# Adaptive layer norm block: per-token head attention and mixed LoRA feed-forward layer

A Trainium2 kernel in raw Bass, and a series of changes to it. Each change is traced through the code, then its result is given.

Each engine runs its own instruction stream: the sync engine loads and stores, the tensor engine does transposes and matmuls into PSUM, and the scalar, vector and GpSimd engines do the copies, layer norms, softmax and scaling. `bank_plan` lists every use of a PSUM bank in the order in which the tensor engine completes them, and use number `u` takes bank `u % BANKS`. The last matmul or transpose of a use increments `psum_written`, and the first reader of a use waits for `written(stage, i)`, which is the use number plus one. The reader that finishes with the bank increments `act_emptied` or `dve_emptied`, and `take` waits for that count of the use eight places earlier. Further semaphores order the SBUF regions, many of which are reused at the same offset by several tensors.

## The inputs

The reference program's inputs, by name, type and shape:

~~~text
L0_attn_hidden_states: float32 [1, 1024, 512]
L0_attn_wq: float32 [512, 512]
L0_attn_bq: float32 [512]
L0_attn_wk: float32 [512, 512]
L0_attn_bk: float32 [512]
L0_attn_wv: float32 [512, 512]
L0_attn_bv: float32 [512]
L0_attn_wl: float32 [512, 512]
L0_attn_bl: float32 [512]
L0_ffn_gate: float32 [8, 16]
L0_ffn_kernel: float32 [512, 512]
L0_ffn_bias: float32 [512]
L0_ffn_lora_A: float32 [16, 32, 512]
L0_ffn_lora_B: float32 [16, 512, 32]
L0_ffn_lora_A_shared: float32 [32, 512]
L0_ffn_lora_B_shared: float32 [512, 32]
L0_c: float32 [1, 512]
L0_wmod: float32 [512, 3072]
~~~

## The kernel

This version passes the check below.

~~~python
from contextlib import ExitStack
import concourse.bass as bass
from concourse import mybir
F32 = mybir.dt.float32
F32R = mybir.dt.float32r
ALU = mybir.AluOpType
ACT = mybir.ActivationFunctionType
AX_X = mybir.AxisListType.X
AX_XY = mybir.AxisListType.XY
P = 128
BANKS = 8
BANK = 512
EPS = 1e-5
V_FIRST = 3
GATE_FLOOR = 0.25
def bank_plan(NB, IC, NHG, NS):
    last = NS - 1
    uses = [("h_t", i, "a") for i in range(IC)]
    uses += [("mod_attn", 0, "v")]
    uses += [("wq_t", i, "v") for i in range(IC)]
    uses += [("h_t", IC + i, "a") for i in range(IC)]
    uses += [("q", i, "a") for i in range(IC)]
    uses += [("wk_t", i, "v") for i in range(IC)]
    uses += [("q", IC + i, "a") for i in range(IC)]
    uses += [("wv_t", i, "v") for i in range(IC)]
    uses += [("k", i, "a") for i in range(2)]
    uses += [("mod_ffn", 0, "v"), ("gate_attn", 0, "v"), ("gate_ffn", 0, "v")]
    uses += [("k", i, "a") for i in range(2, 2 * IC)]
    uses += [("v", i, "a") for i in range(V_FIRST)]
    for s in range(NS):
        uses += [("scores", s, "a")]
        if s % 2 and s // 2 + V_FIRST < 2 * IC:
            uses += [("v", s // 2 + V_FIRST, "a")]
    uses += [("as_t", 0, "a"), ("bs_t", 0, "a")]
    uses += [("b_t", i, "a") for i in range(IC)]
    uses += [("a_eff", i, "a") for i in range(IC // 2)]
    uses += [("ctx", s, "v") for s in range(NS)]
    uses += [("ctx_t", i, "v") for i in range(NHG // 2)]
    uses += [("b_eff", 0, "a")]
    uses += [("ctx_t", i, "v") for i in range(NHG // 2, NHG)]
    uses += [("h2_t", 0, "a"), ("h2_t", 1, "a"), ("b_eff", 1, "a")]
    for j in range(NB):
        if 0 < j < NB - 1:
            uses += [("h2_t", j + 1, "a")]
        uses += [("ax", j, "a"), ("out", j, "v")]
    return uses
def adaln_block(nc, x, wq, bq, wk, bk, wv, bv, gate, kern, bias, lora_a, lora_b, lora_as, lora_bs, cond, wmod, out):
    tokens, hid = x.shape[1], x.shape[2]
    lora_n, rank = lora_a.shape[0], lora_a.shape[1]
    D = 16
    H = hid // D
    NB = tokens // P
    IC = hid // P
    HALF = 2
    SLOT = NB // HALF
    NHG = H // 4
    GB = BANK // (HALF * H)
    NS = P // GB
    NCH = NS // 2
    CH = 2 * BANK
    RCH = CH // H
    SCALE = float(D) ** -0.5
    W = IC * hid
    NBH = NB // 2
    KERN_AT = NS // 2 - 2
    assert NB == 8 and IC == 4 and H == 32 and gate.shape[0] == NB and lora_n * rank == hid and rank == 32
    NG = P // rank
    uses = bank_plan(NB, IC, NHG, NS)
    use_no = {(s, i): u for u, (s, i, _) in enumerate(uses)}
    with ExitStack() as ctx:
        def sb(name, cols):
            return ctx.enter_context(nc.sbuf_tensor(name, [P, cols], F32))
        def sem(name):
            return ctx.enter_context(nc.semaphore(name))
        KB = 1024
        area = -(-nc.sbuf_base // 32) * 32
        sb("area", 192 * KB // 4)
        def at(name, kb, cols, dt=F32):
            return nc.alloc_sbuf_tensor_at(name, [P, cols], dt, offset=area + kb * KB)[:]
        N = NB * hid
        x_r = at("x", 0, N)
        h_full = at("h_full", 16, N)
        wm_attn_r = at("wm_attn", 32, 2 * W)
        wq_nat_r = at("wq_nat", 48, W)
        diag = at("diag", 0, SLOT * H * P)
        h2_hi = at("h2_hi", 0, N, F32R)
        h2_lo = at("h2_lo", 16, N, F32R)
        q_r = at("q", 64, N)
        wk_nat_r = at("wk_nat", 80, W)
        wv_nat_r = at("wv_nat", 88, W)
        k2_r = at("k2", 64, HALF * H * P)
        p_t = at("p_t", 64, HALF * H * P)
        xn2_r = at("xn2", 64, N)
        h2_full = at("h2_full", 80, N)
        wm_rest_r = at("wm_rest", 96, 4 * W)
        k_r = at("k", 112, N)
        sreg = at("s", 96, HALF * H * P)
        b_cat_r = at("b_cat", 96, N)
        kern_nat = at("kern_nat", 112, W)
        b_raw_r = at("b_raw", 120, 2 * hid)
        wA_hi = at("wA_hi", 128, W, F32R)
        wA_lo = at("wA_lo", 136, W, F32R)
        b_t_r = at("b_t", 128, W)
        a_cat_r = at("a_cat", 136, IC * NB * 2 * rank)
        wk_hi = at("wk_hi", 144, W, F32R)
        wk_lo = at("wk_lo", 152, W, F32R)
        v_r = at("v", 144, N)
        xres = at("xres", 144, N)
        hT_hi = at("hT_hi", 160, N, F32R)
        hT_lo = at("hT_lo", 176, N, F32R)
        ctx_r = at("ctx_c", 160, N)
        la_nat_r = at("la_nat", 176, W)
        lb_nat_r = at("lb_nat", 184, W)
        kern_hi = at("kern_hi", 176, W, F32R)
        kern_lo = at("kern_lo", 184, W, F32R)
        gmix_r = sb("gmix", IC * NB // NG * P)
        b_col = sb("b_col", 3 * IC)
        ga_bc = sb("ga_bc", hid)
        gb_bc = sb("gb_bc", hid)
        bs_nat_r = sb("bs_nat", IC * rank)
        ident = sb("ident", P)
        ones = sb("ones", P)
        half_mask = sb("half_mask", HALF)
        d_mask = sb("d_mask", D)
        rank_mask = sb("rank_mask", rank)
        ga_col = sb("ga_col", H)
        gate_col = sb("gate_col", IC * NB)
        silu = sb("silu", 4 * IC)
        modc = sb("modc", 4 * IC)
        axT = sb("axT", 2 * P)
        stats = sb("stats", NB * 6)
        mv = sb("mv", NB * 2)
        std = sb("std", NB)
        rstd = sb("rstd", NB)
        rmax = sb("rmax", 2 * RCH)
        rsum = sb("rsum", 2 * RCH)
        rinv = sb("rinv", 2 * RCH)
        ps = ctx.enter_context(nc.psum_tensor("ps", [P, BANKS * BANK], F32))
        def chunked(reg):
            return reg.rearrange("p (c n) -> p c n", c=IC)
        x_v = xres.rearrange("p (j n) -> p j n", j=NB)
        x_hjd = xres.rearrange("p (j h d) -> p h j d", j=NB, d=D)
        xn_v = x_r.rearrange("p (j n) -> p j n", j=NB)
        xn2 = xn2_r.rearrange("p (j n) -> p j n", j=NB)
        wm_attn = chunked(wm_attn_r)
        wm_rest = chunked(wm_rest_r)
        wq_nat, wk_nat, wv_nat = chunked(wq_nat_r), chunked(wk_nat_r), chunked(wv_nat_r)
        sign_tmp = wm_rest[:, 1, 0:hid]
        q_c, k_c, v_c = (t.rearrange("p (c n) -> p c n", c=IC) for t in (q_r, k_r, v_r))
        k2_j = k2_r.rearrange("p (f n) -> p f n", f=HALF)
        diag_s = diag.rearrange("p (s n) -> p s n", s=SLOT)
        diag_g = diag.rearrange("p (m g) -> p m g", g=P)
        k2_g = k2_r.rearrange("p (n g) -> p n g", g=P)
        pT_g = p_t.rearrange("p (g n) -> p g n", g=P)
        s_rows = sreg.rearrange("p (c r t) -> p c r t", c=NCH, t=H)
        ctx_c = ctx_r.rearrange("p (h g) -> p h g", g=P)
        ctx_w = ctx_r.rearrange("p (h g) -> p g h", g=P)
        h2F = h2_full.rearrange("p (j c t) -> p j c t", j=NB, c=IC)
        gmix = gmix_r[:].rearrange("p (c n) -> p c n", c=IC)
        la_nat, lb_nat = chunked(la_nat_r), chunked(lb_nat_r)
        as_nat = ga_bc
        b_tail = ga_bc
        bs_nat = bs_nat_r[:].rearrange("p (c r) -> p c r", c=IC)
        b_t = chunked(b_t_r)
        a_cat = a_cat_r.rearrange("p (c b r) -> p c b r", c=IC, b=NB)
        b_cat = b_cat_r.rearrange("p (b o) -> p b o", b=NB)
        b_raw = b_raw_r.rearrange("p (q o) -> p q o", q=2)
        psum_written = sem("psum_written")
        dve_emptied = sem("dve_emptied")
        act_emptied = sem("act_emptied")
        dve_chain = sem("dve_chain")
        pool_chain = sem("pool_chain")
        cond_in = sem("cond_in")
        wm_attn_in = [sem(f"wm_attn_in{c}") for c in range(IC)]
        wm_rest_in = sem("wm_rest_in")
        x_in = [sem(f"x_in{j}") for j in range(NB)]
        wq_in = sem("wq_in")
        wk_in = sem("wk_in")
        wv_in = sem("wv_in")
        b_col_in = sem("b_col_in")
        gate_in = sem("gate_in")
        kern_in = sem("kern_in")
        la_in = sem("la_in")
        lb_in = sem("lb_in")
        lsh_in = sem("lsh_in")
        bias_in = sem("bias_in")
        q_diag_in = sem("q_diag_in")
        v_diag_in = sem("v_diag_in")
        k_half_in = sem("k_half_in")
        b_tail_in = sem("b_tail_in")
        b_eff_in = [sem(f"b_eff_in{i}") for i in range(2)]
        out_sent = sem("out_sent")
        ident_made = sem("ident_made")
        diag_zero = sem("diag_zero")
        k2_zero = sem("k2_zero")
        w_hi_made = sem("w_hi_made")
        h_hi_made = sem("h_hi_made")
        h_split = sem("h_split")
        h_split_end = sem("h_split_end")
        silu_ready = sem("silu_ready")
        mod_summed = sem("mod_summed")
        kern_hi_made = sem("kern_hi_made")
        kern_split = sem("kern_split")
        h2_hi_made = sem("h2_hi_made")
        h2_split = sem("h2_split")
        ones_row = sem("ones_row")
        ga_ready = sem("ga_ready")
        gates_ready = sem("gates_ready")
        x_again = sem("x_again")
        exp_c = sem("exp_c")
        var_ready = sem("var_ready")
        std_ready = sem("std_ready")
        xn_ready = sem("xn_ready")
        shifted = sem("shifted")
        exped = sem("exped")
        inv_ready = sem("inv_ready")
        normed = sem("normed")
        turned = sem("turned")
        ctx_gated = sem("ctx_gated")
        ctx_low = sem("ctx_low")
        gmix_made = sem("gmix_made")
        masks_made = sem("masks_made")
        kern_scaled = sem("kern_scaled")
        b_scaled = sem("b_scaled")
        tail_scaled = sem("tail_scaled")
        ones_made = sem("ones_made")
        def bank(stage, i):
            b = use_no[stage, i] % BANKS
            return ps[:, b * BANK:(b + 1) * BANK]
        def written(stage, i):
            return use_no[stage, i] + 1
        def emptied(stage, i):
            u = use_no[stage, i]
            who = uses[u][2]
            return (dve_emptied if who == "v" else act_emptied), sum(1 for w in uses[:u + 1] if w[2] == who)
        block = ctx.enter_context(nc.Block())
        @block.sync
        def _(sp):
            sp.dma_start(silu[:, 0:IC], cond[0].rearrange("(c p) -> p c", p=P),
                         allow_slow_non_contiguous=True).then_inc(cond_in, 16)
            wm = wmod.rearrange("(c p) n -> p c n", p=P)
            xr = x[0].rearrange("(j p) n -> p j n", p=P)
            for j in range(NBH):
                sp.dma_start(xn_v[:, j, :], xr[:, j, :]).then_inc(x_in[j], 16)
            for c in range(IC):
                sp.dma_start(wm_attn[:, c, :], wm[:, c, 0:2 * hid]).then_inc(wm_attn_in[c], 16)
            for c in range(IC):
                sp.dma_start(wq_nat[:, c, :],
                             wq.rearrange("(h c d) n -> c d h n", c=IC, d=D)[c]).then_inc(wq_in, 16)
            for j in range(NBH, NB):
                sp.dma_start(xn_v[:, j, :], xr[:, j, :]).then_inc(x_in[j], 16)
            for c in range(IC):
                sp.dma_start(wk_nat[:, c, :],
                             wk.rearrange("(h c d) n -> c d h n", c=IC, d=D)[c]).then_inc(wk_in, 16)
            for n, bias_row in enumerate((bq, bk)):
                for c in range(IC):
                    sp.dma_start(b_col[:, n * IC + c:n * IC + c + 1],
                                 bias_row.rearrange("(h c d) -> c d h", c=IC, d=D)[c],
                                 allow_slow_non_contiguous=True).then_inc(b_col_in, 16)
            sp.dma_start(b_col[:, 2 * IC:3 * IC], bv.rearrange("(p c) -> p c", c=IC),
                         allow_slow_non_contiguous=True).then_inc(b_col_in, 16)
            sp.dma_start(wm_rest, wm[:, :, 2 * hid:6 * hid]).then_inc(wm_rest_in, 16)
            sp.dma_start(wv_nat, wv.rearrange("(p c) n -> p c n", c=IC)).then_inc(wv_in, 16)
            sp.dma_start(bs_nat, lora_bs.rearrange("(c p) r -> p c r", p=P)).then_inc(lsh_in, 16)
            for n in range(NG):
                for c in range(IC):
                    sp.dma_start(gate_col[rank * n:rank * (n + 1), c * NB:(c + 1) * NB],
                                 gate[:, NG * c + n].partition_broadcast(rank),
                                 allow_slow_non_contiguous=True).then_inc(gate_in, 16)
            sp.wait_ge(diag_zero, SLOT)
            for j in range(NB):
                if j % NBH == 0:
                    sp.wait_ge(*emptied("q", (j // NBH + 1) * IC - 1))
                sp.dma_start(diag_s[j * D:(j + 1) * D, j // HALF, :],
                             q_c[:, :, j * P:(j + 1) * P]).then_inc(q_diag_in, 16)
            sp.wait_ge(ga_ready, 1)
            sp.dma_start(as_nat[0:rank, :], lora_as[:, :]).then_inc(lsh_in, 16)
            sp.dma_start(b_tail[2 * rank:2 * rank + 1, :], bias.rearrange("(a n) -> a n", a=1)).then_inc(bias_in, 16)
            sp.wait_ge(k2_zero, HALF)
            for j in range(NB):
                if j % NBH == 0:
                    sp.wait_ge(*emptied("k", (j // NBH + 1) * IC - 1))
                sp.dma_start(k2_j[j * D:(j + 1) * D, j % HALF, :],
                             k_c[:, :, j * P:(j + 1) * P]).then_inc(k_half_in, 16)
            sp.wait_ge(psum_written, written("v", 2 * IC - 1))
            for c in range(IC):
                sp.dma_start(lb_nat[:, c, :].rearrange("p (n r) -> p n r", r=rank),
                             lora_b[:, c * P:(c + 1) * P, :].rearrange("n p r -> p n r")).then_inc(lb_in, 16)
            sp.dma_start(la_nat, lora_a.rearrange("(c n) r i -> (n r) c i", n=NG)).then_inc(la_in, 16)
            sp.wait_ge(psum_written, written("scores", NS - 1))
            sp.wait_ge(*emptied("v", 2 * IC - 1))
            for s in range(SLOT):
                for f in range(HALF):
                    j = HALF * s + f
                    sp.dma_start(diag_s[32 * s:32 * s + 32, s, f * D * P:(f + 1) * D * P],
                                 v_c[:, :, j * P:(j + 1) * P]).then_inc(v_diag_in, 16)
            sp.wait_ge(v_diag_in, 16 * NB)
            sp.dma_start(xres.rearrange("p (j n) -> p j n", j=NB), xr).then_inc(x_again, 16)
            sp.wait_ge(turned, NCH)
            sp.dma_start(chunked(kern_nat), kern.rearrange("(c p) n -> p c n", p=P)).then_inc(kern_in, 16)
            sp.wait_ge(tail_scaled, 2)
            rows = slice(rank, 2 * rank)
            sp.dma_start(b_cat[rows], b_tail[rows, :].unsqueeze(1).to_broadcast([rank, NB, hid])).then_inc(b_tail_in, 16)
            rows = slice(2 * rank, 2 * rank + 1)
            sp.dma_start(b_cat[rows], b_tail[rows, :].unsqueeze(1).to_broadcast([1, NB, hid])).then_inc(b_tail_in, 16)
            for b in range(NB):
                if b % (NB // 2) == 0:
                    sp.wait_ge(b_scaled, b // (NB // 2) + 1)
                r = slice(32 * (b % 4), 32 * (b % 4) + 32)
                sp.dma_start(b_cat[0:rank, b, :], b_raw[r, b // 4, :]).then_inc(b_eff_in[b // (NB // 2)], 16)
            orow = out[0].rearrange("(j p) n -> p j n", p=P)
            for j in range(NB):
                sp.wait_ge(*emptied("out", j))
                sp.dma_start(orow[:, j, :], x_v[:, j, :]).then_inc(out_sent, 16)
            sp.wait_ge(out_sent, 16 * NB)
        @block.gpsimd
        def _(pool):
            nc.gpsimd.memset(ident[:], 0.0).then_inc(pool_chain, 1)
            pool.wait_ge(pool_chain, 1)
            nc.gpsimd.affine_select(out=ident[:], in_=ident[:], compare_op=ALU.not_equal, fill=1.0, base=0,
                                    pattern=[[-1, P]], channel_multiplier=1).then_inc(ident_made, 1)
            nc.gpsimd.memset(ones[:], 1.0).then_inc(ones_made, 1)
            def take_lo(banks):
                for i in banks:
                    k = i // IC
                    c = slice((i % IC) * tokens + k * BANK, (i % IC) * tokens + (k + 1) * BANK)
                    pool.wait_ge(h_hi_made, i + 1)
                    nc.gpsimd.tensor_tensor(hT_lo[:, c], h_full[:, i * BANK:(i + 1) * BANK], hT_hi[:, c].bitcast(F32),
                                            ALU.subtract).then_inc(h_split, 1)
            def clear(s):
                nc.gpsimd.memset(diag_s[:, s, :], 0.0).then_inc(diag_zero, 1)
            take_lo(range(IC))
            pool.wait_ge(psum_written, written("wq_t", IC - 1))
            clear(2)
            clear(3)
            take_lo(range(IC, IC + 2))
            pool.wait_ge(psum_written, written("h_t", 2 * IC - 1))
            clear(0)
            pool.wait_ge(h_split, IC + 2)
            pool.wait_ge(h_split_end, 2)
            clear(1)
            pool.wait_ge(gate_in, 16 * NG * IC)
            pool.wait_ge(masks_made, 1)
            nc.gpsimd.tensor_tensor(gmix.rearrange("p c (b r) -> p (c b) r", r=rank),
                                    gate_col[:].unsqueeze(2).to_broadcast([P, IC * NB, rank]),
                                    rank_mask[:].unsqueeze(1).to_broadcast([P, IC * NB, rank]),
                                    ALU.mult).then_inc(gmix_made, 1)
            pool.wait_ge(psum_written, written("wv_t", IC - 1))
            nc.gpsimd.memset(k2_j[:, 1, :], 0.0).then_inc(k2_zero, 1)
            pool.wait_ge(q_diag_in, 16 * NB)
            nc.gpsimd.memset(k2_j[:, 0, :], 0.0).then_inc(k2_zero, 1)
            for c in range(NCH):
                b = c % 2
                pool.wait_ge(inv_ready, c + 1)
                nc.gpsimd.tensor_tensor(s_rows[:, c], s_rows[:, c],
                                        rinv[:, b * RCH:(b + 1) * RCH].unsqueeze(2).to_broadcast([P, RCH, H]),
                                        ALU.mult).then_inc(normed, 1)
            pool.wait_ge(gates_ready, 1)
            pool.wait_ge(bias_in, 16)
            pool.wait_ge(normed, NCH)
            r = slice(2 * rank, 2 * rank + 1)
            nc.gpsimd.tensor_tensor(b_tail[r, :], b_tail[r, :], gb_bc[r, :], ALU.mult).then_inc(tail_scaled, 1)
            pool.wait_ge(*emptied("bs_t", 0))
            pool.wait_ge(tail_scaled, 1)
            r = slice(rank, 2 * rank)
            nc.gpsimd.tensor_tensor(b_tail[r, :], b_tail[r, :], gb_bc[r, :], ALU.mult).then_inc(tail_scaled, 1)
            pool.wait_ge(tail_scaled, 2)
            s = 0
            while s < NS:
                if s == KERN_AT:
                    pool.wait_ge(kern_in, 16)
                    nc.gpsimd.tensor_tensor(chunked(kern_nat), chunked(kern_nat),
                                            gb_bc[:].unsqueeze(1).to_broadcast([P, IC, hid]),
                                            ALU.mult).then_inc(kern_scaled, 1)
                n = 2 if s < NS - 2 else 1
                pool.wait_ge(*emptied("ctx", s + n - 1))
                part = ctx_c[:, :, s * GB:(s + n) * GB]
                nc.gpsimd.tensor_tensor(part, part, ga_col[:].unsqueeze(2).to_broadcast([P, H, n * GB]),
                                        ALU.mult).then_inc(ctx_gated, 1)
                s += n
            for i in range(2):
                pool.wait_ge(*emptied("b_eff", i))
                nc.gpsimd.tensor_tensor(b_raw[:, i, :], b_raw[:, i, :], gb_bc[:], ALU.mult).then_inc(b_scaled, 1)
        @block.scalar
        def _(act):
            def empty(stage, i, dst, src=None):
                act.wait_ge(psum_written, written(stage, i))
                nc.scalar.activation(dst, bank(stage, i) if src is None else src, ACT.Copy).then_inc(act_emptied, 1)
            act.wait_ge(cond_in, 16)
            nc.scalar.activation(silu[:, IC:2 * IC], silu[:, 0:IC], ACT.Exp, scale=-1.0).then_inc(exp_c, 1)
            def take_hi(stage, i, hi):
                act.wait_ge(psum_written, written(stage, i))
                nc.scalar.activation(hi[:, i * BANK:(i + 1) * BANK], bank(stage, i), ACT.Copy).then_inc(w_hi_made, 1)
            def deviations(k, j0, j1):
                act.wait_ge(var_ready, k + 1)
                nc.scalar.activation(std[:, j0:j1], mv[:].rearrange("p (j s) -> p j s", s=2)[:, j0:j1, 1],
                                     ACT.Sqrt).then_inc(std_ready, 1)
            def h_t(i):
                act.wait_ge(psum_written, written("h_t", i))
                nc.scalar.activation(h_full[:, i * BANK:(i + 1) * BANK], bank("h_t", i), ACT.Identity,
                                     bias=modc[:, i % IC:i % IC + 1],
                                     scale=modc[:, IC + i % IC:IC + i % IC + 1]).then_inc(act_emptied, 1)
            def project(stage, i, dst, n):
                act.wait_ge(psum_written, written(stage, i))
                c = i % IC
                nc.scalar.activation(dst[:, c, (i // IC) * BANK:(i // IC + 1) * BANK], bank(stage, i), ACT.Identity,
                                     bias=b_col[:, n * IC + c:n * IC + c + 1]).then_inc(act_emptied, 1)
            deviations(0, 0, NBH)
            act.wait_ge(*emptied("mod_attn", 0))
            for i in range(IC):
                h_t(i)
                take_hi("wq_t", i, wA_hi)
            deviations(1, NBH, NB)
            for i in range(IC, 2 * IC):
                h_t(i)
            act.wait_ge(b_col_in, 16 * (2 * IC + 1))
            for i in range(IC):
                project("q", i, q_c, 0)
            for i in range(IC):
                take_hi("wk_t", i, wk_hi)
            for i in range(IC, 2 * IC):
                project("q", i, q_c, 0)
            for i in range(IC):
                take_hi("wv_t", i, wA_hi)
            act.wait_ge(mod_summed, 2)
            for i in range(2 * IC):
                project("k", i, k_c, 1)
            for i in range(V_FIRST):
                project("v", i, v_c, 2)
            def exp_chunk(c):
                act.wait_ge(shifted, c + 1)
                nc.scalar.activation(s_rows[:, c], s_rows[:, c], ACT.Exp, scale=SCALE).then_inc(exped, 1)
            act.wait_ge(k_half_in, 16 * NB)
            act.wait_ge(gates_ready, 1)
            for c in range(NCH):
                for s in (2 * c, 2 * c + 1):
                    empty("scores", s, sreg[:, s * BANK:(s + 1) * BANK])
                if c + V_FIRST < 2 * IC:
                    project("v", c + V_FIRST, v_c, 2)
                if c:
                    exp_chunk(c - 1)
            exp_chunk(NCH - 1)
            act.wait_ge(psum_written, written("as_t", 0))
            nc.scalar.activation(a_cat[:, :, :, rank:2 * rank],
                                 bank("as_t", 0)[:, 0:IC * rank].rearrange("p (c r) -> p c r", c=IC)
                                 .unsqueeze(2).to_broadcast([P, IC, NB, rank]), ACT.Copy).then_inc(act_emptied, 1)
            empty("bs_t", 0, b_tail[rank:2 * rank, :], bank("bs_t", 0)[0:rank, :])
            for i in range(IC):
                empty("b_t", i, b_t[:, i, :])
            for i in range(IC // 2):
                empty("a_eff", i, a_cat[:, 2 * i:2 * i + 2, :, 0:rank],
                      bank("a_eff", i).rearrange("p (c b r) -> p c b r", c=2, b=NB))
            act.wait_ge(v_diag_in, 16 * NB)
            for s in range(NS):
                act.wait_ge(psum_written, written("ctx", s))
                nc.scalar.activation(ctx_w[:, s * GB:(s + 1) * GB, :],
                                     bank("ctx", s).rearrange("p (g f h) -> p g f h", f=HALF, h=H)[:, :, 0, :],
                                     ACT.Copy, scale=half_mask[:, 0:1]).then_inc(ctx_low, 1)
                if s == KERN_AT + 4:
                    act.wait_ge(kern_scaled, 1)
                    nc.scalar.activation(kern_hi, kern_nat, ACT.Copy).then_inc(kern_hi_made, 1)
            empty("b_eff", 0, b_raw[:, 0, :])
            def h2_t(j):
                act.wait_ge(psum_written, written("h2_t", j))
                for c in range(IC):
                    ins = nc.scalar.activation(h2F[:, j, c, :], bank("h2_t", j)[:, c * P:(c + 1) * P], ACT.Identity,
                                               bias=modc[:, 2 * IC + c:2 * IC + c + 1],
                                               scale=modc[:, 3 * IC + c:3 * IC + c + 1])
                ins.then_inc(act_emptied, 1)
                act.wait_ge(*emptied("h2_t", j))
                nc.scalar.activation(h2_hi[:, j * hid:(j + 1) * hid], h2_full[:, j * hid:(j + 1) * hid],
                                     ACT.Copy).then_inc(h2_hi_made, 1)
            deviations(2, 0, 2)
            act.wait_ge(*emptied("mod_ffn", 0))
            h2_t(0)
            deviations(3, 2, 4)
            h2_t(1)
            empty("b_eff", 1, b_raw[:, 1, :])
            for j in range(NB):
                if 0 < j < NB - 1:
                    h2_t(j + 1)
                if j >= 2:
                    act.wait_ge(psum_written, written("out", j - 2))
                empty("ax", j, axT[0:2 * rank, (j % 2) * P:(j % 2 + 1) * P], bank("ax", j)[0:2 * rank, 0:P])
                if j % 2 == 0 and j + 4 < NB:
                    deviations(4 + j // 2, j + 4, j + 6)
        @block.vector
        def _(dve):
            chain = [0]
            def link(ins):
                chain[0] += 1
                ins.then_inc(dve_chain, 1)
                dve.wait_ge(dve_chain, chain[0])
            mv_v = mv[:].rearrange("p (j s) -> p j s", s=2)
            nc.vector.memset(axT[2 * rank:2 * rank + 1, :], 1.0).then_inc(ones_row, 1)
            dve.wait_ge(exp_c, 1)
            link(nc.vector.tensor_scalar(silu[:, 2 * IC:3 * IC], silu[:, IC:2 * IC], 1.0, None, ALU.add))
            link(nc.vector.reciprocal(silu[:, 3 * IC:4 * IC], silu[:, 2 * IC:3 * IC]))
            nc.vector.tensor_tensor(silu[:, 2 * IC:3 * IC], silu[:, 0:IC], silu[:, 3 * IC:4 * IC],
                                    ALU.mult).then_inc(silu_ready, 1)
            def layer_norm_stats(j0, j1, x_v, arrived=None):
                for j in range(j0, j1):
                    if arrived:
                        dve.wait_ge(arrived[j], 16)
                    ins = nc.vector.bn_stats(stats[:, 6 * j:6 * j + 6], x_v[:, j, :])
                link(ins)
                for j in range(j0, j1):
                    ins = nc.vector.bn_aggr(mv_v[:, j, :], stats[:, 6 * j:6 * j + 6])
                link(ins)
                nc.vector.tensor_scalar(mv_v[:, j0:j1, 1], mv_v[:, j0:j1, 1], EPS, None, ALU.add).then_inc(var_ready, 1)
            def normalise(k, j0, j1, dst, x_v):
                dve.wait_ge(std_ready, k + 1)
                link(nc.vector.reciprocal(rstd[:, j0:j1], std[:, j0:j1]))
                for j in range(j0, j1):
                    nc.vector.tensor_scalar(dst[:, j, :], x_v[:, j, :], mv_v[:, j, 0:1], rstd[:, j:j + 1],
                                            ALU.subtract, ALU.mult).then_inc(xn_ready, 1)
            def modulation(w, arrived):
                dve.wait_ge(silu_ready, 1)
                dve.wait_ge(arrived[0], 16)
                link(nc.vector.tensor_scalar(w[:, 0], w[:, 0], silu[:, 2 * IC:2 * IC + 1], None, ALU.mult))
                for c in range(1, IC):
                    dve.wait_ge(arrived[c], 16)
                    ins = nc.vector.scalar_tensor_tensor(out=w[:, 0], in0=w[:, c],
                                                         scalar=silu[:, 2 * IC + c:2 * IC + c + 1], in1=w[:, 0],
                                                         op0=ALU.mult, op1=ALU.add)
                    if c + 1 < IC:
                        link(ins)
                ins.then_inc(mod_summed, 1)
            def mod_columns(stage, o0):
                dve.wait_ge(psum_written, written(stage, 0))
                nc.vector.tensor_copy(modc[:, o0:o0 + IC], bank(stage, 0)[:, 0:IC])
                nc.vector.tensor_scalar(modc[:, o0 + IC:o0 + 2 * IC], bank(stage, 0)[:, IC:2 * IC], 1.0, None,
                                        ALU.add).then_inc(dve_emptied, 1)
            weights_taken = [0]
            def take_lo(stage, i, hi, lo):
                weights_taken[0] += 1
                dve.wait_ge(w_hi_made, weights_taken[0])
                c = slice(i * BANK, (i + 1) * BANK)
                nc.vector.tensor_tensor(lo[:, c], bank(stage, i), hi[:, c].bitcast(F32),
                                        ALU.subtract).then_inc(dve_emptied, 1)
            def take_h_hi(i):
                c = slice((i % IC) * tokens + i // IC * BANK, (i % IC) * tokens + (i // IC + 1) * BANK)
                dve.wait_ge(*emptied("h_t", i))
                nc.vector.tensor_copy(hT_hi[:, c], h_full[:, i * BANK:(i + 1) * BANK]).then_inc(h_hi_made, 1)
            layer_norm_stats(0, NBH, xn_v, x_in)
            normalise(0, 0, NBH, xn_v, xn_v)
            modulation(wm_attn, wm_attn_in)
            dve.wait_ge(ident_made, 1)
            nc.vector.tensor_reduce(half_mask[:], ident[:].rearrange("p (s f d) -> p f s d", f=HALF, d=D), AX_XY, ALU.add)
            nc.vector.tensor_reduce(d_mask[:], ident[:].rearrange("p (j d) -> p d j", d=D), AX_X, ALU.add)
            nc.vector.tensor_reduce(rank_mask[:], ident[:].rearrange("p (n r) -> p r n", r=rank), AX_X,
                                    ALU.add).then_inc(masks_made, 1)
            mod_columns("mod_attn", 0)
            for i in range(IC):
                take_h_hi(i)
                take_lo("wq_t", i, wA_hi, wA_lo)
            layer_norm_stats(NBH, NB, xn_v, x_in)
            normalise(1, NBH, NB, xn_v, xn_v)
            for i in range(IC, 2 * IC):
                take_h_hi(i)
            for i in range(IC + 2, 2 * IC):
                c = slice(i % IC * tokens + BANK, i % IC * tokens + 2 * BANK)
                dve.wait_ge(h_hi_made, i + 1)
                nc.vector.tensor_tensor(hT_lo[:, c], h_full[:, i * BANK:(i + 1) * BANK], hT_hi[:, c].bitcast(F32),
                                        ALU.subtract).then_inc(h_split_end, 1)
            for i in range(IC):
                take_lo("wk_t", i, wk_hi, wk_lo)
            modulation(wm_rest, [wm_rest_in] * IC)
            for i in range(IC):
                take_lo("wv_t", i, wA_hi, wA_lo)
            mod_columns("mod_ffn", 2 * IC)
            dve.wait_ge(masks_made, 1)
            for name, dst in (("gate_attn", ga_bc), ("gate_ffn", gb_bc)):
                dve.wait_ge(psum_written, written(name, 0))
                link(nc.vector.tensor_scalar(sign_tmp, bank(name, 0), 0.0, 2.0, ALU.is_ge, ALU.mult))
                nc.vector.scalar_tensor_tensor(out=dst[:], in0=sign_tmp, scalar=-1.0, in1=bank(name, 0),
                                               op0=ALU.add, op1=ALU.mult).then_inc(dve_emptied, 1)
                dve.wait_ge(*emptied(name, 0))
                link(nc.vector.tensor_scalar(dst[:], dst[:], GATE_FLOOR, None, ALU.max))
                ins = nc.vector.scalar_tensor_tensor(out=dst[:], in0=sign_tmp, scalar=-1.0, in1=dst[:],
                                                     op0=ALU.add, op1=ALU.mult)
                if name == "gate_attn":
                    link(ins)
                    link(nc.vector.tensor_tensor(sign_tmp.rearrange("p (h d) -> p h d", d=D),
                                                 ga_bc[:].rearrange("p (h d) -> p h d", d=D),
                                                 d_mask[:].unsqueeze(1).to_broadcast([P, H, D]), ALU.mult))
                    ins = nc.vector.tensor_reduce(ga_col[:], sign_tmp.rearrange("p (h d) -> p h d", d=D), AX_X,
                                                  ALU.add)
                    ins.then_inc(ga_ready, 1)
                    dve.wait_ge(ga_ready, 1)
                else:
                    ins.then_inc(gates_ready, 1)
            def row_max(c):
                b = c % 2
                dve.wait_ge(*emptied("scores", 2 * c + 1))
                m = rmax[:, b * RCH:(b + 1) * RCH]
                link(nc.vector.tensor_reduce(m, s_rows[:, c], AX_X, ALU.max))
                nc.vector.tensor_tensor(s_rows[:, c], s_rows[:, c], m.unsqueeze(2).to_broadcast([P, RCH, H]),
                                        ALU.subtract).then_inc(shifted, 1)
            def row_sum(c):
                b = c % 2
                dve.wait_ge(exped, c + 1)
                link(nc.vector.tensor_reduce(rsum[:, b * RCH:(b + 1) * RCH], s_rows[:, c], AX_X, ALU.add))
                if c >= 2:
                    dve.wait_ge(normed, c - 1)
                nc.vector.reciprocal(rinv[:, b * RCH:(b + 1) * RCH], rsum[:, b * RCH:(b + 1) * RCH]).then_inc(inv_ready, 1)
            for c in range(NCH):
                row_max(c)
                if c:
                    row_sum(c - 1)
            def turn(c):
                dve.wait_ge(normed, c + 1)
                nc.vector.transpose(p_t[:, c * CH:(c + 1) * CH], sreg[:, c * CH:(c + 1) * CH]).then_inc(turned, 1)
            dve.wait_ge(psum_written, written("scores", NS - 1))
            turn(0)
            row_sum(NCH - 1)
            for c in range(1, NCH):
                turn(c)
            for s in range(NS):
                dve.wait_ge(ctx_low, s + 1)
                dst = ctx_w[:, s * GB:(s + 1) * GB, :]
                nc.vector.scalar_tensor_tensor(
                    out=dst, in0=bank("ctx", s).rearrange("p (g f h) -> p g f h", f=HALF, h=H)[:, :, 1, :],
                    scalar=half_mask[:, 1:2], in1=dst, op0=ALU.mult, op1=ALU.add).then_inc(dve_emptied, 1)
                if s == KERN_AT + 4:
                    dve.wait_ge(kern_hi_made, 1)
                    nc.vector.tensor_tensor(kern_lo, kern_nat, kern_hi.bitcast(F32),
                                            ALU.subtract).then_inc(kern_split, 1)
            dve.wait_ge(x_again, 16)
            for i in range(NHG):
                dve.wait_ge(psum_written, written("ctx_t", i))
                dst = x_hjd[:, 4 * i:4 * i + 4]
                nc.vector.tensor_tensor(dst, bank("ctx_t", i).rearrange("p (h j d) -> p h j d", h=4, d=D), dst,
                                        ALU.add).then_inc(dve_emptied, 1)
            dve.wait_ge(*emptied("ctx_t", NHG - 1))
            def split_h2(j):
                c = slice(j * hid, (j + 1) * hid)
                dve.wait_ge(h2_hi_made, j + 1)
                nc.vector.tensor_tensor(h2_lo[:, c], h2_full[:, c], h2_hi[:, c].bitcast(F32),
                                        ALU.subtract).then_inc(h2_split, 1)
            layer_norm_stats(0, 2, x_v)
            normalise(2, 0, 2, xn2, x_v)
            layer_norm_stats(2, 4, x_v)
            split_h2(0)
            normalise(3, 2, 4, xn2, x_v)
            split_h2(1)
            for j in range(NB):
                if 0 < j < NB - 1:
                    split_h2(j + 1)
                if j % 2 == 0 and j + 4 < NB:
                    layer_norm_stats(j + 4, j + 6, x_v)
                if j % 2 == 1 and j + 3 < NB:
                    normalise(4 + j // 2, j + 3, j + 5, xn2, x_v)
                dve.wait_ge(psum_written, written("out", j))
                nc.vector.tensor_tensor(x_v[:, j, :], bank("out", j), x_v[:, j, :], ALU.add).then_inc(dve_emptied, 1)
        @block.tensor
        def _(pe):
            def take(stage, i):
                u = use_no[stage, i]
                if u >= BANKS:
                    pe.wait_ge(*emptied(*uses[u - BANKS][0:2]))
                return bank(stage, i)
            def mod_columns(stage, w, cols):
                dst = take(stage, 0)
                for n, o0 in enumerate(cols):
                    ins = nc.tensor.matmul(dst[:, n:n + 1], w[:, 0, o0:o0 + P], ones[:, 0:1], start=True, stop=True)
                ins.then_inc(psum_written, 1)
            def gate_rows(stage, o0):
                nc.tensor.matmul(take(stage, 0), ones[:], wm_rest[:, 0, o0:o0 + hid],
                                 start=True, stop=True).then_inc(psum_written, 1)
            def transposes(stage, i, blocks):
                dst = take(stage, i)
                for n, src in enumerate(blocks):
                    k, m = src.shape[0], src.shape[1]
                    ins = nc.tensor.transpose(dst[0:m, n * k:(n + 1) * k], src, ident[0:k, 0:k])
                ins.then_inc(psum_written, 1)
            def weight_t(stage, w_nat, chunks):
                for i in chunks:
                    transposes(stage, i, [w_nat[:, c, i * P:(i + 1) * P] for c in range(IC)])
            def split_product(dst, a_hi, a_lo, b_hi, b_lo, start, stop):
                nc.tensor.matmul(dst, a_hi, b_lo, start=start, stop=False)
                nc.tensor.matmul(dst, a_lo, b_hi, start=False, stop=False)
                return nc.tensor.matmul(dst, a_hi, b_hi, start=False, stop=stop)
            def project_part(dst, k, o, c, w_hi, w_lo):
                t = slice(c * tokens + k * BANK, c * tokens + (k + 1) * BANK)
                w = slice(c * hid + o * P, c * hid + (o + 1) * P)
                return split_product(dst, w_hi[:, w], w_lo[:, w], hT_hi[:, t], hT_lo[:, t], c == 0, c == IC - 1)
            def project(stage, i, w_hi, w_lo):
                dst = take(stage, i)
                for c in range(IC):
                    ins = project_part(dst, i // IC, i % IC, c, w_hi, w_lo)
                ins.then_inc(psum_written, 1)
            def h_t(k):
                pe.wait_ge(xn_ready, (k + 1) * NBH)
                for i in range(IC):
                    transposes("h_t", k * IC + i,
                               [xn_v[:, j, i * P:(i + 1) * P] for j in range(k * NBH, (k + 1) * NBH)])
            pe.wait_ge(ident_made, 1)
            h_t(0)
            pe.wait_ge(ones_made, 1)
            pe.wait_ge(mod_summed, 1)
            mod_columns("mod_attn", wm_attn, [c * P for c in range(2 * IC)])
            pe.wait_ge(wq_in, 16 * IC)
            weight_t("wq_t", wq_nat, range(IC))
            for c in range(IC):
                pe.wait_ge(h_split, c + 1)
                pe.wait_ge(*emptied("wq_t", c))
                for o in range(IC):
                    ins = project_part(take("q", o) if c == 0 else bank("q", o), 0, o, c, wA_hi, wA_lo)
                    if c == IC - 1:
                        ins.then_inc(psum_written, 1)
                if c == IC - 2:
                    h_t(1)
            pe.wait_ge(wk_in, 16 * IC)
            weight_t("wk_t", wk_nat, range(IC))
            pe.wait_ge(h_split, IC + 2)
            pe.wait_ge(h_split_end, 2)
            for i in range(IC, 2 * IC):
                project("q", i, wA_hi, wA_lo)
            pe.wait_ge(wv_in, 16)
            weight_t("wv_t", wv_nat, range(IC))
            pe.wait_ge(*emptied("wk_t", IC - 1))
            for i in range(2):
                project("k", i, wk_hi, wk_lo)
            pe.wait_ge(mod_summed, 2)
            mod_columns("mod_ffn", wm_rest, [hid + c * P for c in range(2 * IC)])
            gate_rows("gate_attn", 0)
            gate_rows("gate_ffn", 3 * hid)
            for i in range(2, 2 * IC):
                project("k", i, wk_hi, wk_lo)
            pe.wait_ge(*emptied("wv_t", IC - 1))
            for i in range(V_FIRST):
                project("v", i, wA_hi, wA_lo)
            pe.wait_ge(q_diag_in, 16 * NB)
            pe.wait_ge(k_half_in, 16 * NB)
            for s in range(NS):
                dst = take("scores", s)
                for n in range(GB):
                    g = s * GB + n
                    ins = nc.tensor.matmul(dst[:, n * HALF * H:(n + 1) * HALF * H], diag_g[:, :, g], k2_g[:, :, g],
                                           start=True, stop=True)
                ins.then_inc(psum_written, 1)
                if s % 2 and s // 2 + V_FIRST < 2 * IC:
                    project("v", s // 2 + V_FIRST, wA_hi, wA_lo)
            pe.wait_ge(lsh_in, 32)
            transposes("as_t", 0, [as_nat[0:rank, c * P:(c + 1) * P] for c in range(IC)])
            transposes("bs_t", 0, [bs_nat[:, c, :] for c in range(IC)])
            pe.wait_ge(lb_in, 16 * IC)
            weight_t("b_t", lb_nat, range(IC))
            pe.wait_ge(la_in, 16)
            pe.wait_ge(gmix_made, 1)
            for i in range(IC // 2):
                dst = take("a_eff", i)
                for n in range(2):
                    ic = 2 * i + n
                    for c in range(IC):
                        ins = nc.tensor.matmul(dst[:, n * NB * rank:(n + 1) * NB * rank],
                                               la_nat[:, c, ic * P:(ic + 1) * P], gmix[:, c, :],
                                               start=(c == 0), stop=(c == IC - 1))
                ins.then_inc(psum_written, 1)
            def b_eff(i, chunks):
                for c in chunks:
                    dst = take("b_eff", i) if c == 0 else bank("b_eff", i)
                    ins = nc.tensor.matmul(dst, gmix[:, c, i * P:(i + 1) * P], b_t[:, c, :],
                                           start=(c == 0), stop=(c == IC - 1))
                    if c == IC - 1:
                        ins.then_inc(psum_written, 1)
            pe.wait_ge(v_diag_in, 16 * NB)
            for s in range(NS):
                if s % 2 == 0:
                    pe.wait_ge(turned, s // 2 + 1)
                dst = take("ctx", s)
                for n in range(GB):
                    g = s * GB + n
                    ins = nc.tensor.matmul(dst[:, n * HALF * H:(n + 1) * HALF * H], diag_g[:, :, g], pT_g[:, g, :],
                                           start=True, stop=True)
                ins.then_inc(psum_written, 1)
            pe.wait_ge(*emptied("b_t", IC - 1))
            b_eff(0, range(IC // 2))
            pe.wait_ge(ctx_gated, NS // 2 + 1)
            for i in range(NHG):
                if i == NHG // 2:
                    b_eff(0, range(IC // 2, IC))
                transposes("ctx_t", i, [ctx_c[:, h, :] for h in range(4 * i, 4 * i + 4)])
            def h2_t(j):
                pe.wait_ge(xn_ready, NB + j + 1)
                transposes("h2_t", j, [xn2[:, j, c * P:(c + 1) * P] for c in range(IC)])
            b_eff(1, range(IC - 1))
            h2_t(0)
            h2_t(1)
            b_eff(1, [IC - 1])
            for j in range(NB):
                if 0 < j < NB - 1:
                    h2_t(j + 1)
                pe.wait_ge(*emptied("h2_t", j))
                if j == 0:
                    pe.wait_ge(*emptied("a_eff", IC // 2 - 1))
                dst = take("ax", j)[0:2 * rank, 0:P]
                for c in range(IC):
                    ins = nc.tensor.matmul(dst, a_cat[:, c, j, :], h2F[:, j, c, :], start=(c == 0), stop=(c == IC - 1))
                ins.then_inc(psum_written, 1)
                if j == 0:
                    pe.wait_ge(kern_split, 1)
                pe.wait_ge(h2_split, j + 1)
                dst = take("out", j)
                for c in range(IC):
                    t, o = slice(j * hid + c * P, j * hid + (c + 1) * P), slice(c * hid, (c + 1) * hid)
                    split_product(dst, h2_hi[:, t], h2_lo[:, t], kern_hi[:, o], kern_lo[:, o], c == 0, False)
                if j == 0:
                    pe.wait_ge(ones_row, 1)
                    pe.wait_ge(b_tail_in, 32)
                if j % (NB // 2) == 0:
                    pe.wait_ge(b_eff_in[j // (NB // 2)], 16 * (NB // 2))
                pe.wait_ge(*emptied("ax", j))
                rows = 2 * rank + 1
                nc.tensor.matmul(dst, axT[0:rows, (j % 2) * P:(j % 2 + 1) * P], b_cat[0:rows, j, :],
                                 start=False, stop=True).then_inc(psum_written, 1)
_INS = ["L0_attn_hidden_states", "L0_attn_wq", "L0_attn_bq", "L0_attn_wk", "L0_attn_bk", "L0_attn_wv", "L0_attn_bv",
        "L0_ffn_gate", "L0_ffn_kernel", "L0_ffn_bias", "L0_ffn_lora_A", "L0_ffn_lora_B", "L0_ffn_lora_A_shared",
        "L0_ffn_lora_B_shared", "L0_c", "L0_wmod"]
_OUTS = [((1, 1024, 512), "float32")]
def kernel(**inputs):
    import numpy as _np
    import concourse.bacc as _bacc
    from concourse import mybir as _mybir
    from concourse.bass_utils import run_bass_kernel_spmd as _run
    nc = _bacc.Bacc("TRN2", target_bir_lowering=False, num_devices=1)
    arrays, args = {}, []
    for name in _INS:
        a = _np.ascontiguousarray(inputs[name])
        arrays[f"in_{name}_dram"] = a
        args.append(nc.dram_tensor(f"in_{name}_dram", a.shape, _mybir.dt.from_np(a.dtype), kind="ExternalInput").ap())
    for i, (shape, dtype) in enumerate(_OUTS):
        dt = _mybir.dt.from_np(_np.dtype(dtype))
        args.append(nc.dram_tensor(f"out_{i}_dram", shape, dt, kind="ExternalOutput").ap())
    adaln_block(nc, *args)
    r = _run(nc, [arrays], core_ids=[0])
    return r.results[0]["out_0_dram"]
~~~

## The check

Each version is built for the chip and then run in the instruction-level simulator with its race detector on. The run must end, and the outputs must be finite and agree with the reference within bounds. A version can fail by a data race (a PSUM bank conflict among them), a semaphore race, a deadlock, NaN or inf, wrong values, a read of memory that it has not written, or a refusal by the build. The simulator fills memory that was never written with NaN and refuses most reads of bytes that still belong to an earlier tile.

## Change 1, to the kernel above

~~~diff
--- before.py
+++ after.py
@@ -776,11 +776,9 @@
                                            start=True, stop=True)
                 ins.then_inc(psum_written, 1)
             pe.wait_ge(*emptied("b_t", IC - 1))
-            b_eff(0, range(IC // 2))
+            b_eff(0, range(IC))
             pe.wait_ge(ctx_gated, NS // 2 + 1)
             for i in range(NHG):
-                if i == NHG // 2:
-                    b_eff(0, range(IC // 2, IC))
                 transposes("ctx_t", i, [ctx_c[:, h, :] for h in range(4 * i, 4 * i + 4)])
             def h2_t(j):
                 pe.wait_ge(xn_ready, NB + j + 1)
~~~

The tensor engine now issues all four matmuls of `b_eff(0, ...)` before the `ctx_t` loop instead of two before it and two halfway; `bank_plan` stays as it was. Two things are to be checked: whether the bank that `take("b_eff", 0)` returns has been emptied of its earlier `ctx` use, and whether `psum_written` reaches `written("ctx_t", 0)` only after those transposes finish.

In the plan `b_eff` 0 is use 92, bank 4, and the use eight places earlier is `ctx` 12, use 84. `take("b_eff", 0)` waits for that use's `dve_emptied` count, 29, before the first of the four matmuls. The bank is empty when the group starts, so this place holds.

`ctx` 15 leaves `psum_written` at 88. The last matmul of `b_eff(0, range(IC))` now makes it 89, and the transposes of `ctx_t` 0 make it 90. The plan still has `ctx_t` 0 as use 88, so the vector engine waits for 89 and passes once `b_eff` 0 is complete. It then reads bank 0 while the four transposes of `ctx_t` 0 may still be writing it.

`pe.wait_ge(ctx_gated, NS // 2 + 1)` delays only the tensor engine, and its `take` waits only for `ctx` 8. Nothing orders the two accesses. The PSUM page of the Trainium skill says that the hardware does not arbitrate such a pair. `ctx_t` 1 to 3 are read one use early in the same way.

Verdict: it fails with a data race.

Result: the version failed with a data race.

~~~text
PsumBankConflict: PSUM bank conflict (core 0): DVE READ(ps) and the earlier PE WRITE(ps) both use PSUM bank 0, partitions 0-31, and nothing orders them: the earlier instruction is PE instruction #690 and engine DVE is only synchronized with PE instructions through #686. Two engines may not access one 2048-byte PSUM bank within the same 32-partition quadrant at the same time, reads included and whether or not their bytes overlap (here partitions 0-127 on PE and 0-127 on DVE): the bank is one single-ported RAM per partition and the hardware does not arbitrate. On trn2 the NEFF runs to completion and NRT reports TRAINIUM_NC_ERROR_TYPE_PSUM_COLLISION (NRT_EXEC_COMPLETED_WITH_ERR, code 1004), a colliding read can return corrupted data and a colliding Activation or DVE write is mostly dropped; measured for every pairing of a PE write, an Activation read or write and a DVE read or write in one block, clean across quadrants and across banks. Order the two with a semaphore wait, or put them on different banks. (neuron-cc's scheduler fences such pairs, in a pass concourse does not run; Tile serializes the accesses to each PSUM bank.)
[cut]
~~~

## Change 2, to the kernel above

~~~diff
--- before.py
+++ after.py
@@ -35,9 +35,8 @@
     uses += [("b_t", i, "a") for i in range(IC)]
     uses += [("a_eff", i, "a") for i in range(IC // 2)]
     uses += [("ctx", s, "v") for s in range(NS)]
-    uses += [("ctx_t", i, "v") for i in range(NHG // 2)]
     uses += [("b_eff", 0, "a")]
-    uses += [("ctx_t", i, "v") for i in range(NHG // 2, NHG)]
+    uses += [("ctx_t", i, "v") for i in range(NHG)]
     uses += [("h2_t", 0, "a"), ("h2_t", 1, "a"), ("b_eff", 1, "a")]
     for j in range(NB):
         if 0 < j < NB - 1:
@@ -320,24 +319,22 @@
             nc.gpsimd.affine_select(out=ident[:], in_=ident[:], compare_op=ALU.not_equal, fill=1.0, base=0,
                                     pattern=[[-1, P]], channel_multiplier=1).then_inc(ident_made, 1)
             nc.gpsimd.memset(ones[:], 1.0).then_inc(ones_made, 1)
-            def take_lo(banks):
-                for i in banks:
-                    k = i // IC
+            def take_lo(k):
+                for i in range(k * IC, (k + 1) * IC):
                     c = slice((i % IC) * tokens + k * BANK, (i % IC) * tokens + (k + 1) * BANK)
                     pool.wait_ge(h_hi_made, i + 1)
                     nc.gpsimd.tensor_tensor(hT_lo[:, c], h_full[:, i * BANK:(i + 1) * BANK], hT_hi[:, c].bitcast(F32),
                                             ALU.subtract).then_inc(h_split, 1)
             def clear(s):
                 nc.gpsimd.memset(diag_s[:, s, :], 0.0).then_inc(diag_zero, 1)
-            take_lo(range(IC))
+            take_lo(0)
             pool.wait_ge(psum_written, written("wq_t", IC - 1))
             clear(2)
             clear(3)
-            take_lo(range(IC, IC + 2))
+            take_lo(1)
             pool.wait_ge(psum_written, written("h_t", 2 * IC - 1))
             clear(0)
-            pool.wait_ge(h_split, IC + 2)
-            pool.wait_ge(h_split_end, 2)
+            pool.wait_ge(h_split, 2 * IC)
             clear(1)
             pool.wait_ge(gate_in, 16 * NG * IC)
             pool.wait_ge(masks_made, 1)
@@ -558,11 +555,6 @@
             normalise(1, NBH, NB, xn_v, xn_v)
             for i in range(IC, 2 * IC):
                 take_h_hi(i)
-            for i in range(IC + 2, 2 * IC):
-                c = slice(i % IC * tokens + BANK, i % IC * tokens + 2 * BANK)
-                dve.wait_ge(h_hi_made, i + 1)
-                nc.vector.tensor_tensor(hT_lo[:, c], h_full[:, i * BANK:(i + 1) * BANK], hT_hi[:, c].bitcast(F32),
-                                        ALU.subtract).then_inc(h_split_end, 1)
             for i in range(IC):
                 take_lo("wk_t", i, wk_hi, wk_lo)
             modulation(wm_rest, [wm_rest_in] * IC)
@@ -641,8 +633,8 @@
             layer_norm_stats(0, 2, x_v)
             normalise(2, 0, 2, xn2, x_v)
             layer_norm_stats(2, 4, x_v)
+            normalise(3, 2, 4, xn2, x_v)
             split_h2(0)
-            normalise(3, 2, 4, xn2, x_v)
             split_h2(1)
             for j in range(NB):
                 if 0 < j < NB - 1:
@@ -713,8 +705,7 @@
                     h_t(1)
             pe.wait_ge(wk_in, 16 * IC)
             weight_t("wk_t", wk_nat, range(IC))
-            pe.wait_ge(h_split, IC + 2)
-            pe.wait_ge(h_split_end, 2)
+            pe.wait_ge(h_split, 2 * IC)
             for i in range(IC, 2 * IC):
                 project("q", i, wA_hi, wA_lo)
             pe.wait_ge(wv_in, 16)
@@ -776,11 +767,9 @@
                                            start=True, stop=True)
                 ins.then_inc(psum_written, 1)
             pe.wait_ge(*emptied("b_t", IC - 1))
-            b_eff(0, range(IC // 2))
+            b_eff(0, range(IC))
             pe.wait_ge(ctx_gated, NS // 2 + 1)
             for i in range(NHG):
-                if i == NHG // 2:
-                    b_eff(0, range(IC // 2, IC))
                 transposes("ctx_t", i, [ctx_c[:, h, :] for h in range(4 * i, 4 * i + 4)])
             def h2_t(j):
                 pe.wait_ge(xn_ready, NB + j + 1)
~~~

The change runs `b_eff(0)` whole before `ctx_t` in plan and code, gives GpSimd every `hT_lo` subtraction under `h_split`, and moves `normalise(3, ...)` ahead of `split_h2(0)`. Two things are to be checked: whether `h_split` at `2 * IC` covers every `hT_lo` write before `clear(1)` and `project("q", ...)`, and whether `psum_written` increments follow `bank_plan` through `b_eff` and `ctx_t`.

GpSimd's `take_lo(0)` and `take_lo(1)` issue eight subtractions, and no other engine increments `h_split`. A count of `2 * IC` = 8 therefore needs all eight to complete. Each had waited for `h_hi_made` at `i + 1`, so the vector engine's reads of `h_full` are over as well. `clear(1)` overwrites `h_full` only after 8, and `project("q", ...)` for 4 to 7 reads `hT_lo` only after 8.

After `ctx` 15 the count is 88. `b_eff(0, range(IC))` makes 89 and `ctx_t` 0 to 7 make 90 to 97; the plan has them as uses 88 and 89 to 96. `take("b_eff", 0)` waits for `ctx` 8 in bank 0, and `ctx_t` 7 waits there for `b_eff` 0.

`normalise(3, ...)` needs `std_ready` at 4. The scalar engine gives it after its `h2_t(0)`, which needs the transposes allowed by `xn_ready` 9, from `normalise(2, ...)`. None of that needs `split_h2(0)`, so the new order closes no circle.

Verdict: it passes the check.

Result: the version passed the check.

## Change 3, to the kernel above

~~~diff
--- before.py
+++ after.py
@@ -562,7 +562,7 @@
                 c = slice(i % IC * tokens + BANK, i % IC * tokens + 2 * BANK)
                 dve.wait_ge(h_hi_made, i + 1)
                 nc.vector.tensor_tensor(hT_lo[:, c], h_full[:, i * BANK:(i + 1) * BANK], hT_hi[:, c].bitcast(F32),
-                                        ALU.subtract).then_inc(h_split_end, 1)
+                                        ALU.subtract).then_inc(h_split, 1)
             for i in range(IC):
                 take_lo("wk_t", i, wk_hi, wk_lo)
             modulation(wm_rest, [wm_rest_in] * IC)
~~~

The two `hT_lo` subtractions on the vector engine now increment `h_split` instead of `h_split_end`. Two things are to be checked: whether each wait on `h_split` still implies that the particular `hT_lo` pieces its waiter needs are written, and whether the waits for `h_split_end` at 2 in the GpSimd and tensor streams are still reached.

GpSimd increments `h_split` for pieces 0 to 5, and the vector engine now adds two increments for pieces 6 and 7. The tensor engine's `pe.wait_ge(h_split, c + 1)` must mean that piece `c` is written. The vector subtractions follow `take_h_hi` 4 to 7, whose input comes through the scalar engine from the tensor engine's `h_t(1)`. That call stands at `if c == IC - 2:`, after the wait for 3 and before the wait for 4.

Waits for 1 to 3 thus see only GpSimd's increments. Nothing orders the vector increments after the wait for 4 or after GpSimd's piece 3. Three GpSimd pieces and one vector increment also make 4, and the tensor engine would then read piece 3 of `hT_lo` unwritten. This is a fault on a chip too.

`h_split_end` has no increment left, so both waits for it at 2 would park. That second fault is met later: in the tensor stream it stands after the wait for 4 and the `wk_t` transposes, and the vector increments do not depend on it.

Verdict: it fails with a semaphore race.

Result: the version failed with a semaphore race.

~~~text
SemaphoreRace: DVE (I-682) increments semaphore 141:h_split from 6 to 7 and is not ordered after PE (I-1073)'s wait for it >= 4, which can be met by Pool (I-226) (incremented it to 4) and also by this update: on hardware the wait may pass after either.
~~~

## Change 4, to the kernel above

~~~diff
--- before.py
+++ after.py
@@ -13,8 +13,10 @@
 EPS = 1e-5
 V_FIRST = 3
 GATE_FLOOR = 0.25
+def out_parts(NB, hid):
+    parts = [(j, slice(0, hid)) for j in range(NB - 1)]
+    return parts + [(NB - 1, slice(0, hid // 2)), (NB - 1, slice(hid // 2, hid))]
 def bank_plan(NB, IC, NHG, NS):
-    last = NS - 1
     uses = [("h_t", i, "a") for i in range(IC)]
     uses += [("mod_attn", 0, "v")]
     uses += [("wq_t", i, "v") for i in range(IC)]
@@ -33,16 +35,19 @@
             uses += [("v", s // 2 + V_FIRST, "a")]
     uses += [("as_t", 0, "a"), ("bs_t", 0, "a")]
     uses += [("b_t", i, "a") for i in range(IC)]
-    uses += [("a_eff", i, "a") for i in range(IC // 2)]
+    uses += [("a_eff", i, "a") for i in range(IC - 1)]
     uses += [("ctx", s, "v") for s in range(NS)]
-    uses += [("ctx_t", i, "v") for i in range(NHG // 2)]
-    uses += [("b_eff", 0, "a")]
-    uses += [("ctx_t", i, "v") for i in range(NHG // 2, NHG)]
-    uses += [("h2_t", 0, "a"), ("h2_t", 1, "a"), ("b_eff", 1, "a")]
+    uses += [("a_eff", IC - 1, "a")]
+    uses += [("ctx_t", i, "v") for i in range(NHG)]
+    uses += [("b_eff", 0, "a"), ("h2_t", 0, "a"), ("h2_t", 1, "a")]
     for j in range(NB):
         if 0 < j < NB - 1:
             uses += [("h2_t", j + 1, "a")]
-        uses += [("ax", j, "a"), ("out", j, "v")]
+        uses += [("ax", j, "v")]
+        if j == 0:
+            uses += [("b_eff", 1, "a")]
+        uses += [("out", j, "v")]
+    uses += [("out", NB, "v")]
     return uses
 def adaln_block(nc, x, wq, bq, wk, bk, wv, bv, gate, kern, bias, lora_a, lora_b, lora_as, lora_bs, cond, wmod, out):
     tokens, hid = x.shape[1], x.shape[2]
@@ -62,6 +67,8 @@
     SCALE = float(D) ** -0.5
     W = IC * hid
     NBH = NB // 2
+    XN_ACT = range(NB // 4, NBH)
+    XN_DVE = NB - len(XN_ACT)
     KERN_AT = NS // 2 - 2
     assert NB == 8 and IC == 4 and H == 32 and gate.shape[0] == NB and lora_n * rank == hid and rank == 32
     NG = P // rank
~~~

The change adds `out_parts`, `XN_ACT` and `XN_DVE`, and rewrites `bank_plan` with more `a_eff` and `out` uses, moved `b_eff` uses, and `ax` marked `"v"`; the engine streams stay unchanged. Two things are to be checked: whether the tensor engine's `psum_written` increments match the plan's uses in number and order, and whether `emptied("ax", j)` names the semaphore that `ax`'s reader increments.

The plan now has `a_eff` 0 to 2 as uses 70 to 72 and `ctx` 0 to 15 as 73 to 88. The tensor engine still writes two `a_eff` uses (`range(IC // 2)`), so `ctx` `s` raises `psum_written` to 73 + `s`, while `written("ctx", s)` is 74 + `s`.

`ctx` 7 is use 80, so its `take` waits for `a_eff` 2, `act_emptied` at 57. The scalar engine has made 56 with `a_eff` 1. Its next such increment is `empty("b_eff", 0, ...)`, behind its loop over all sixteen `ctx` uses. The tensor engine stops with the count at 79, from `ctx` 6. The scalar engine clears `ctx` 0 to 5 and stops at `ctx` 6, which asks for 80, and only `ctx` 7 could give that. The circle is closed.

`ax` is now `"v"`, so `emptied("ax", 0)` names `dve_emptied` at 41, while `empty("ax", ...)` increments `act_emptied`. The vector engine's 41st increment would be `out` 0, whose last matmul stands behind that wait. This second circle lies beyond `ctx` 7 and is not reached.

Verdict: it deadlocks.

Result: the version deadlocked.

~~~text
DeadlockException: Deadlock detected!
simulate(): machine quiescent with 68 timeline(s) still parked — deadlock:
  core 0 I-1673: parked on DeviceAcquire { device: Engine { engine: PE, component: WAIT_STAGE }, role: OTHER, parts: DeviceParts { mask: 65535, mode: 0 } }
  core 0 I-1673: parked on SemWait { wait: SyncWait { sync_type: semaphore, id: 102, ant_name: Some("act_emptied"), wait_mode: sem_ge_imm, wait_value: Some(57), wait_reg: None }, receive_overhead_ns: 29 }
  core 0 I-1674: parked on DeviceAcquire { device: Engine { engine: PE, component: WAIT_STAGE }, role: OTHER, parts: DeviceParts { mask: 65535, mode: 0 } }
  core 0 I-1675: parked on DeviceAcquire { device: Engine { engine: PE, component: WAIT_STAGE }, role: OTHER, parts: DeviceParts { mask: 65535, mode: 0 } }
[cut]
~~~
